# A change to a kernel

A Trainium2 kernel in raw Bass. Each change is traced through the code before it is run; then its result is given, and at the end why.

## The inputs

From the reference program:

~~~python
kernel_name = 'mk_gnn_resnorm_d2_gnn_r8_81a827'
~~~

The reference program's inputs, by name, type and shape:

~~~text
x: float32 [6250, 128]
src: int32 [100000]
dst: int32 [100000]
edge_attr_128: float32 [100000, 128]
edge_type_100: int32 [100000]
L0_gnn_fc_w: float32 [512, 128]
L0_gnn_attn: float32 [100, 4, 128]
L1_gnn_W: float32 [128, 128]
L1_gnn_b: float32 [128]
L1_gnn_a1_w: float32 [128]
L1_gnn_a1_b: float32 [1]
L1_gnn_a2_w: float32 [128]
L1_gnn_a2_b: float32 [1]
~~~

## The kernel

This version passes the check below. Parts that the changes do not touch are left out, as marked.

~~~python
from contextlib import ExitStack
import concourse.bass as bass
from concourse import mybir
ALU = mybir.AluOpType
ACT = mybir.ActivationFunctionType
AX = mybir.AxisListType
F32 = mybir.dt.float32
BF16 = mybir.dt.bfloat16
I32 = mybir.dt.int32
U16 = mybir.dt.uint16
F16 = mybir.dt.float16
F32R = mybir.dt.float32r
P = 128
N = 6250
E = 100000
NP = P * -(-N // P)
BN = 122
BMUL, BSHIFT = 2149, 18
NS = -(-N // BN)
NX = NS * BN
NLAST = N - (NS - 1) * BN
PMAIN = 112
CHUNKS = [(q, min(q + 8, NS)) for q in range(0, NS, 8)]
RUNS = [(0, 32), (32, 44), (44, NS)]
EARLY = RUNS[1][1]
TAIL = 48
BY_DVE = [q for q in range(NS) if (q % 4 == 3 if q < RUNS[0][1] else q % 2 == 1)]
BY_ACT = [q for q in range(NS) if q not in BY_DVE]
HC = 4
HCHUNKS = NS // HC
TG = 4
X_DVE = 3
GE = TG * P
G0 = 4 * -(-E // (4 * GE))
EP = G0 * GE
T0 = G0 * TG
HALF = T0 // 2
G1 = 8 * -(-(G0 + NS) // 8)
G1_LEAST = 8 * -(-G0 // 8)
T1 = G1 * TG
W = 64
NREL, NH = 100, 4
D4 = NH * P
SLOTS = 4
S1 = 8
LAG = 5
AHEAD = 5
I1_FIRST = G1_LEAST - 2 * 8 + AHEAD
D1 = 4
HROW = P + 2
HX = P + 3
OROW = P + 1
BIG = 1.0e30
SLOPE0, SLOPE1, EPS = 0.2, 0.01, 1e-5
J = 32
PARTS3 = 3
RSLOTS = 4
RLAG = 3
CH = -(-T1 // P)
NEAR_W = 5
NEAR_FIRST = 11
NEAR_PER = 4
NEAR_BACK = 0
NEAR_N = CH * P // (NEAR_PER * TG)
TS = CH * P * P
TRASH = 2 * TS
MAX_PASSES = max(-(-NP // W), GE // J)
PASS_IN = 16 * TG * G0 // SLOTS
PASS_SC = 16 * G0 // SLOTS
PAIR_BITS = 10
OH_ACT = list(range(5, NS, 6))
LOW_BITS = 12
def build(nc, x, x_t, e, src_pg, dst_pg, dst_g, rel_g, fcT, attn, WT, Wn, b, a1, a1b, a2, a2b, out):
    with ExitStack() as ctx:
        def sb(name, shape, dt=F32):
            return ctx.enter_context(nc.sbuf_tensor(name, shape, dt))
        def sem(name):
            return ctx.enter_context(nc.semaphore(name))
        def sems(name, n):
            return [sem(f"{name}{i}") for i in range(n)]
        base_dram = nc.dram_tensor("base_dram", (2, G0), I32).ap()
        table = nc.dram_tensor("sorted_edges", (TRASH + NS * J, 1), F32).ap()
        h_dram = nc.dram_tensor("h_rows", (NX + 1, HROW), F32).ap()
        h_blocks = h_dram[0:NX, :].rearrange("(b p) k -> p b k", p=BN)
        near_dram = nc.dram_tensor("near_records", (NEAR_N, P), I32).ap()
        near_row = near_dram.rearrange("m r -> (m r)")
        far_dram = nc.dram_tensor("far_rows", ((NEAR_N + 1) * P, HROW), F32).ap()
        loc_dram = nc.dram_tensor("sorted_sources", (TS // GE, GE), BF16).ap()
        iota_i = sb("iota_i", [P, 2 * P], I32)
        iota_row = sb("iota_row", [P, P])
        iota_ci = sb("iota_ci", [P, 1], I32)
        iota_col = sb("iota_col", [P, 1])
        neg_col = sb("neg_col", [P, 1])
        ident = sb("ident", [P, P])
        ident_b = sb("ident_b", [P, P], BF16)
        tri = sb("tri", [P, P])
        tri_b = sb("tri_b", [P, P], BF16)
        tri_high = sb("tri_high", [P, P], BF16)
        pair_col = sb("pair_col", [P, NS // 2], BF16)
        odd_b = sb("odd_b", [P, T0], BF16)
        neg_row = sb("neg_row", [P, NS])
        sel = sb("sel", [P, 2 * NS - 1], BF16)
        ones = sb("ones", [P, P])
        neg_big = sb("neg_big", [P, 1])
        eps_col = sb("eps_col", [P, 1])
        fc_sb = sb("fc_sb", [P, D4])
        at_p = sb("at_p", [NREL, 2, D4], F32R)
        w_out = sb("w_out", [P, P])
        wt_sb = sb("wt_sb", [P, HX])
# ... lines 110 to 162 left out
        msg = room[:, e_end:].rearrange("p (s u k) -> p s u k", s=2, u=TG)
        rel_sb = sb("rel_sb", [NREL, 2, GE], I32)
        rel_abs = sb("rel_abs", [NREL, GE])
        rel_oh = sb("rel_oh", [NREL, 2, GE], F32R)
        boh = sb("boh", [P, 2, TG, NS])
        joh = sb("joh", [P, 2, TG, J])
# ... lines 169 to 210 left out
        near_raw, near_dst = [w_flat[:, 2 * GE + j * P:2 * GE + (j + 1) * P].bitcast(I32) for j in (NEAR_W, NEAR_W + 1)]
        near_off, far_off = [rel_abs[:, j * NEAR_PER * NEAR_N:(j + 1) * NEAR_PER * NEAR_N].bitcast(I32) for j in range(2)]
        near_off_v, far_off_v = [f.rearrange("p (m c) -> p m c", c=NEAR_PER)[:, :, NEAR_PER - 1] for f in (near_off, far_off)]
        near_at = S1 * GE // 2 + SLOTS * GE
        near_bf, near_lo, near_in, near_b, far_idx = [
            accT[:, near_at + j * NEAR_N:near_at + (j + 1) * NEAR_N] for j in range(5)]
        spare = e_end + HROW
        near_pw, far_n = room[:, spare:spare + NEAR_W], room[:, spare + NEAR_W:spare + NEAR_W + 1]
        trips, far_col = [room[:, spare + NEAR_W + j:spare + NEAR_W + j + 1].bitcast(I32) for j in (1, 2)]
        near_b, far_idx = near_b.bitcast(I32), far_idx.bitcast(I32)
        neg_near = accT[:, near_at + 5 * NEAR_N:near_at + 13 * NEAR_N].rearrange("p (m w) -> p m w", w=8)
        near_gap = boh[:, :, :, :].rearrange("p s u k -> p (s u k)").bitcast(BF16)[:, 0:NEAR_W * P].rearrange(
            "p (w r) -> p w r", w=NEAR_W)
        loc_b = hs[:, :, :].rearrange("p a k -> p (a k)")[:, GE:GE + CH * P // 2].bitcast(BF16)
        loc_row = z[:, 1, :, :].rearrange("p a k -> p (a k)").bitcast(BF16).rearrange("p (s k) -> p s k", s=RSLOTS)
        at_f, at_r = z_flat[0:NREL, 0:D4], z_flat[0:NREL, D4:2 * D4]
        pos = [y_flat[:, 0:T0], z_flat[:, 0:T0]]
        hs_flat = hs[:, :, :].rearrange("p a k -> p (a k)")
# ... lines 229 to 234 left out
        both = z_flat[:, 0:CH * P].bitcast(I32)
        near_sd = sd.rearrange("p (m r) -> p m r", r=NEAR_PER * TG)[:, :, NEAR_PER * TG - 1]
        near_both = both.rearrange("p (m r) -> p m r", r=NEAR_PER * TG)[:, :, NEAR_PER * TG - 1]
        msg_flat = msg[:, :, :, :].rearrange("p s u k -> p (s u k)")
# ... lines 239 to 242 left out
        before = accT[0:NS, 2 * GE:2 * GE + T0]
# ... lines 244 to 254 left out
        FP = [ctx.enter_context(nc.psum_tensor(f"FP{i}", [P, 2, 512], F32)) for i in range(2)]
        WP = [ctx.enter_context(nc.psum_tensor(f"WP{i}", [P, 512], F32)) for i in range(2)]
        def turned(q):
            return FP[q // HC % 2][0:BN, 0, q % HC * P:(q % HC + 1) * P]
        def h_raw(q):
            bank = (FP[q // HC % 2][0:BN, 1, :], WP[q // HC % 2][0:BN, :])[q % HC // 2]
            return bank[:, q % 2 * HX:(q % 2 + 1) * HX]
        EPS_T = ctx.enter_context(nc.psum_tensor("EP", [P, 512], F32))
        AP_ = ctx.enter_context(nc.psum_tensor("AP", [P, 512], F32))
        def rows_of(k):
            return FP[k % 2][:, 0, :]
        def back_of(k):
            return (EPS_T[:, 0:2 * TG * PARTS3], FP[0][:, 1, 0:2 * TG * PARTS3])[k % 2]
        near_p = WP[1][:, 0:HROW]
        def is_near(g):
            return g % NEAR_PER == NEAR_PER - 1 and g >= NEAR_FIRST
        def near_count(g):
            return g - (NEAR_FIRST - NEAR_PER)
        def sums_of(k):
            return (AP_[:, 0:OROW], FP[1][:, 1, 0:OROW])[k % 2]
# ... lines 275 to 329 left out
        sp_turn = sem("sp_turn")
# ... lines 331 to 353 left out
        near_out, near_loaded, far_loaded = e_in[0], e_in[1], e_in[2]
# ... lines 355 to 408 left out
        NLOADS = 12
        def pass_count(eng):
            eng.wait_ge(s_passes, 1)
            return eng.value_load(passes[0:1, 0:1], min_val=1, max_val=MAX_PASSES)
        def group_count(eng):
            eng.wait_ge(s_count, 1)
            return eng.value_load(more_groups[0:1, 0:1], min_val=0, max_val=G1 - G1_LEAST)
        def landed(g, k):
            return 16 * TG + (g - k) * (6 if is_near(k + 2 * S1) else 8)
        def trip_count(eng):
            eng.wait_ge(s_trips, 1)
            return eng.value_load(trips[0:1, 0:1], min_val=1, max_val=NEAR_N)
        def meet(eng, p):
            eng.sem_inc(pass_end, 1)
            eng.wait_ge(pass_go, p + 1)
            eng.sem_inc(meet_turn, 1)
        block = ctx.enter_context(nc.Block())
        @block.sync
        def _(sp):
# ... lines 428 to 454 left out
            def group(g, k, lead):
                if not lead:
                    sp.wait_ge(f_done, 2 * (g - SLOTS + 1))
                sp.dma_start(e_sb[:, k % SLOTS, :, :],
                             e[bass.ds(g * P, P), :].rearrange("p (u k) -> p u k", u=TG)).then_inc(e_in[k % SLOTS], 16)
                if k >= 2 or not lead:
                    sp.wait_ge(rel_absd, g - 1)
                sp.dma_start(rel_sb[:, k % 2, :],
                             rel_g[bass.ds(g, 1), :].to_broadcast([NREL, GE])).then_inc(rel_in[k % 2], 16)
            with sp.Fori(0, pass_count(sp)) as p:
                for k in range(SLOTS):
# ... lines 466 to 468 left out
                for k in range(SLOTS):
                    sp.wait_ge(sc_in[k], PASS_SC * (p + 1))
                    sp.sem_inc(sp_turn, 1)
                sp.wait_ge(pass_end, 4)
                for signal in (*pass_sems, pass_end):
                    sp.sem_clear(signal)
                sp.sem_inc(pass_go, 1)
            for side_of in range(2):
                sp.dma_start(tab[:, side_of, :].rearrange("p (c r) -> p c r", r=P),
                             table[side_of * TS:(side_of + 1) * TS, :].rearrange("(c p r) k -> p c (r k)", p=P, r=P)
                             ).then_inc(s_srt, 16)
            def sources(g, k, lead):
                if not lead:
                    sp.wait_ge(mT_ready, g - RSLOTS + 1)
                sp.dma_start(loc_row[:, k % RSLOTS, :],
                             loc_dram[bass.ds(g, 1), :].to_broadcast([P, GE])).then_inc(loc_in[k % RSLOTS], 16)
            for c in range(HCHUNKS):
                sp.wait_ge(n_hb, HC * (c + 1))
                sp.dma_start(h_blocks[0:PMAIN, HC * c:HC * (c + 1), :],
                             h_sb[0:PMAIN, HC * c:HC * (c + 1), 0:HROW]).then_inc(h_out, 16)
                if c == HCHUNKS // 2:
                    sp.wait_ge(s_loc, 1)
                    sp.dma_start(loc_dram.rearrange("g (u r) -> (g u) r", r=P).rearrange("(c p) r -> p c r", p=P),
                                 loc_b.rearrange("p (c r) -> p c r", r=P)).then_inc(loc_out, 16)
                    sp.dma_start(near_dram.rearrange("(c a) r -> a c r", c=CH),
                                 loc_i[NEAR_PER * TG - 1:P:NEAR_PER * TG, :].rearrange("p (c r) -> p c r", r=P)).then_inc(near_out, 16)
            sp.wait_ge(loc_out, 16)
            sp.wait_ge(near_out, 16)
            for k in range(RSLOTS):
                sources(k, k, True)
            n_trips = trip_count(sp)
            sp.sem_inc(far_put, 16)
            with sp.Fori(0, n_trips) as j:
                sp.wait_ge(far_landed, j * 16 + 16)
                sp.dma_start(far_dram[bass.ds(j * P + P, P), :], far_got).then_inc(far_put, 16)
                sp.wait_ge(far_put, j * 16 + 32)
                sp.sem_inc(sp_turn, 1)
            def near_records(g):
                if not isinstance(g, int) or g > NEAR_FIRST:
                    sp.wait_ge(near_shifted, g - NEAR_FIRST)
                sp.dma_start(near_raw[0:BN, :],
                             near_row[bass.ds((g - (NEAR_PER - 1)) * (P // NEAR_PER), P)].rearrange("(o r) -> o r", o=1)
                             .to_broadcast([BN, P])).then_inc(near_loaded, 16)
            def far_row(g):
                r = sp.value_load(far_off[0:1, bass.ds(g, 1)], min_val=0, max_val=NEAR_N * P)
                if not isinstance(g, int) or g > NEAR_FIRST:
                    sp.wait_ge(near_added, g - NEAR_FIRST)
                sp.dma_start(far_rows, far_dram[bass.ds(r, P), :]).then_inc(far_loaded, 16)
            def near_loads(g, k, base):
                if is_near(base + k + 2):
                    near_records(g + 2)
                if is_near(base + k - NEAR_BACK):
                    far_row(g - NEAR_BACK)
            more = group_count(sp)
            for g in range(RSLOTS, G1_LEAST - S1):
                sources(g, g % S1, False)
                near_loads(g, g % S1, g - g % S1)
            with sp.Fori(G1_LEAST - S1, sp.snap(more + (G1_LEAST - S1 + 1)), S1) as i:
                for k in range(S1):
                    sources(i + k, k, False)
                    near_loads(i + k, k, G1_LEAST - S1)
            sp.wait_ge(h_out, 16 * HCHUNKS)
            sp.wait_ge(h_small, 16 * HCHUNKS)
            for q0, q1 in CHUNKS:
                full = min(q1, NS - 1)
                sp.wait_ge(fin_act, sum(q < q1 for q in BY_ACT))
                sp.wait_ge(fin_dve, sum(q < q1 for q in BY_DVE))
                sp.dma_start(out[q0 * BN:full * BN, :].rearrange("(b p) k -> p b k", p=BN)[0:PMAIN, :, :],
                             xn[0:PMAIN, q0:full, :]).then_inc(s_out, 16)
            sp.dma_start(out[(NS - 1) * BN:N, :], xn[0:NLAST, NS - 1, :]).then_inc(s_out, 16)
            sp.wait_ge(s_out, 16 * (len(CHUNKS) + 1))
        @block.gpsimd
        def _(pool):
            pool.iota(iota_i[:, :], pattern=[[1, 2 * P]], base=0, channel_multiplier=0).then_inc(s_iota, 1)
            pool.iota(iota_ci[:, :], pattern=[[0, 1]], base=0, channel_multiplier=1).then_inc(s_iota, 1)
            pool.memset(zero, 0.0).then_inc(s_clear, 1)
            pool.memset(one_row[:, :], 1.0).then_inc(s_clear, 1)
            pool.memset(off[:, :], 0.0).then_inc(s_clear, 1)
            pool.memset(pos[0], 0.0).then_inc(s_clear, 1)
            pool.memset(s1t[:, :], 0.0).then_inc(s_clear, 1)
            pool.wait_ge(s_const, 2)
            pool.memset(pos[1], 0.0).then_inc(s_clear, 1)
            pool.wait_ge(s_filled, 48)
            def group(g, k, lead):
                if not lead:
                    pool.wait_ge(agg_done, g - SLOTS + 1)
                    pool.sem_inc(pool_turn, 1)
                for u in range(TG):
                    pool.indirect_dma_start(xg[:, k, u, 0:P], None, x[:, :], bass.IndirectOffsetOnAxis(
                        ap=pk[:, g, u:u + 1], axis=0)).then_inc(xg_in[k], 16)
            def scatter(g, k, lead):
                pool.wait_ge(r_copied, g + 1)
                if k:
                    pool.wait_ge(sc_in[k - 1], PASS_SC * p + 16 + (g - k) * 4)
                elif not lead:
                    pool.wait_ge(sc_in[SLOTS - 1], PASS_SC * p + g * 4)
                pool.sem_inc(pool_turn, 1)
                pool.indirect_dma_start(table[:, :], bass.IndirectOffsetOnAxis(ap=spot_i[:, g:g + 1], axis=0),
                                        runs[:, k, :], None).then_inc(sc_in[k], 16)
            with pool.Fori(0, pass_count(pool)) as p:
                for k in range(SLOTS):
                    group(k, k, True)
                    if k >= RLAG:
                        scatter(k - RLAG, k - RLAG, True)
                for g in range(SLOTS, G0):
                    group(g, g % SLOTS, False)
                    scatter(g - RLAG, (g - RLAG) % SLOTS, False)
# ... lines 576 to 588 left out
            def group1(g, k, lead):
                if not lead:
                    pool.wait_ge(step_done, g - S1 + 5)
                    pool.sem_inc(pool_turn, 1)
                for u in range(TG - is_near(g)):
                    pool.indirect_dma_start(hg[k][:, u, :], None, h_dram[:, :], bass.IndirectOffsetOnAxis(
                        ap=sd[:, g * TG + u:g * TG + u + 1], axis=0)).then_inc(g_in[k], 16)
            def late_group1(g, k):
                pool.wait_ge(i1_ready, g - (I1_FIRST - 1))
                pool.wait_ge(step_done, g - S1 + 5)
                pool.sem_inc(pool_turn, 1)
                for u in range(TG - is_near(k + 2 * S1)):
                    pool.indirect_dma_start(hg[k][:, u, :], None, h_dram[:, :], bass.IndirectOffsetOnAxis(
                        ap=idx1[:, k, u:u + 1], axis=0)).then_inc(g_in[k], 16)
            more = group_count(pool)
            for k in range(S1):
                group1(k, k, True)
                if k == 1:
                    n_trips = trip_count(pool)
                    with pool.Fori(0, n_trips) as j:
                        pool.wait_ge(far_picked, j + 1)
                        pool.sem_inc(pool_turn, 1)
                        pool.indirect_dma_start(far_got, None, h_dram[:, :], bass.IndirectOffsetOnAxis(
                            ap=far_col[:, 0:1], axis=0)).then_inc(far_landed, 16)
            for g in range(S1, I1_FIRST):
                group1(g, g % S1, False)
            for g in range(I1_FIRST, G1_LEAST - S1):
                late_group1(g, g % S1)
            with pool.Fori(G1_LEAST - S1, pool.snap(more + (G1_LEAST - S1 + 1)), S1) as i:
                for k in range(S1):
                    late_group1(i + k, k)
# ... lines 620 to 627 left out
        def _(act):
# ... lines 629 to 652 left out
            def relation(g, k, lead):
                act.wait_ge(rel_in[k % 2], 16 + (g - k % 2) * 8)
                if not (lead and k == 0):
                    act.wait_ge(rel_ready, g)
                nc.scalar.activation(rel_abs[:, :], rel_sb[:, k % 2, :], ACT.Abs,
                                     bias=neg_col[0:NREL, :]).then_inc(rel_absd, 1)
                act.wait_ge(rel_absd, g + 1)
                if k >= 2 or not lead:
                    act.wait_ge(w_done, TG * (g - 1))
                nc.scalar.activation(rel_oh[:, k % 2, :], rel_abs[:, :], ACT.Relu, bias=1.0,
                                     scale=-1.0).then_inc(rel_ready, 1)
            def copy(g, k, lead, u):
                act.wait_ge(w_done, TG * g + u + 1)
                if u % 2 == 0 and not (lead and 2 * k + u // 2 < 2):
                    act.wait_ge(z_done, 2 * g + u // 2 - 1)
                nc.scalar.activation(w_sb[:, u // 2, u % 2, :], WP[u % 2][:, :], ACT.Copy).then_inc(w_copied, 1)
            def blocks(g, k, lead):
                if k >= 2 or not lead:
                    act.wait_ge(r_done, g - 1)
                for u in range(TG):
                    ins = nc.scalar.activation(boh[:, k % 2, u, :],
                                               onehot[:, :, bass.ds(g * TG + u, 1)].rearrange("p b o -> p (b o)"),
                                               ACT.Identity, bias=0.0, scale=pay[:, bass.ds(g * TG + u, 1)])
                ins.then_inc(boh_ready, 1)
            def window_gap(g, k, lead):
                if not (lead and k == 0):
                    act.wait_ge(doh_ready, g)
                for u in range(TG):
                    ins = nc.scalar.activation(win_gap[:, u, :], iota_row[:, 0:W], ACT.Abs,
                                               bias=dloc[:, g * TG + u:g * TG + u + 1], scale=-1.0)
                ins.then_inc(gap_made, 1)
            def window(g, k, lead):
                act.wait_ge(gap_made, g + 1)
                if k >= 2 or not lead:
                    act.wait_ge(agg_done, g - 1)
                nc.scalar.activation(doh[:, k % 2, :, :], win_gap[:, :, :], ACT.Relu, bias=1.0,
                                     scale=-1.0).then_inc(doh_ready, 1)
            def compact(g, k, lead):
                act.wait_ge(r_done, g + 1)
                if not lead:
                    act.wait_ge(sc_in[k], PASS_SC * p + 16 + (g - k - SLOTS) * 4)
                nc.scalar.activation(runs[:, k, :], EPS_T[0:NS, 0:J], ACT.Copy).then_inc(r_copied, 1)
            def step(g, k, lead, left=SLOTS):
                blocks(g, k, lead)
                copy(g, k, lead, 0)
                window_gap(g, k, lead)
                copy(g, k, lead, 1)
                if left > 1:
                    relation(g + 1, (k + 1) % SLOTS, lead and k < SLOTS - 1)
                copy(g, k, lead, 2)
                window(g, k, lead)
                copy(g, k, lead, 3)
                compact(g, k, lead)
# ... lines 706 to 733 left out
            def idx(g, k):
                act.wait_ge(g_in[k], landed(g - S1, k))
                nc.scalar.activation(idx1[:, k, :], sd[:, bass.ds(g * TG, TG)], ACT.Copy).then_inc(i1_ready, 1)
            def block_s1(g, k, lead):
                if not lead:
                    act.wait_ge(step_done, g - S1 + 2)
                nc.scalar.activation(mparts[:, k, 0, :], s1_parts[:, bass.ds(g, 1), :].rearrange("p o c -> p (o c)"),
                                     ACT.Copy).then_inc(s1_ready, 1)
            def penalty(g, k, lead):
                act.wait_ge(mT_ready, g + 1)
                if k >= SLOTS or not lead:
                    act.wait_ge(v_done, g - 3)
                nc.scalar.activation(pen[:, k % SLOTS, :], mT[:, k % SLOTS, :], ACT.Identity, bias=neg_big[:, :],
                                     scale=BIG).then_inc(pen_ready, 1)
            def decays(g, k, lead):
                act.wait_ge(m_ready, g + 1)
                if k >= SLOTS or not lead:
                    act.wait_ge(st_ready, g - 3)
                nc.scalar.activation(decay[:, k % SLOTS:k % SLOTS + 1], dm[:, k % SLOTS:k % SLOTS + 1], ACT.Exp).then_inc(decay_ready, 1)
            def probs(g, k, lead):
                act.wait_ge(ed_ready, g + 1)
                if k >= 2 or not lead:
                    act.wait_ge(h_scaled, TG * (g - 1))
                nc.scalar.activation(pr[:, k % 2, :], ed[:, k % 2, :], ACT.Exp).then_inc(pr_ready, 1)
            def scale(g, k, lead):
                act.wait_ge(pr_ready, g + 1)
                for u in range(TG):
                    nc.scalar.activation(hg[k][:, u, 0:P + 1], hg[k][:, u, 0:P + 1], ACT.Identity, bias=0.0,
                                         scale=pr[:, k % 2, u:u + 1]).then_inc(h_scaled, 1)
            def near_onehot(g, k):
                act.wait_ge(near_shifted, near_count(g))
                for w in range(NEAR_W):
                    ins = nc.scalar.activation(near_gap[0:BN, w, :], near_dst[0:BN, :], ACT.Abs,
                                               bias=neg_near[0:BN, :, :].rearrange("p m w -> p (m w)")[:, bass.ds((g - (NEAR_PER - 1)) * (8 // NEAR_PER) + w, 1)])
                ins.then_inc(near_gapped, NEAR_PER)
                act.wait_ge(near_gapped, near_count(g))
                if not isinstance(g, int) or g > NEAR_FIRST:
                    act.wait_ge(near_done, g - NEAR_FIRST)
                nc.scalar.activation(near_oh[0:BN, :, :], near_gap[0:BN, :, :], ACT.Relu, bias=1.0,
                                     scale=-1.0).then_inc(near_hot, NEAR_PER)
            def step1(g, k, lead, ahead=True, near=True):
                if near and is_near(k + 5 + (0 if lead else 2 * S1)):
                    near_onehot(g + 5, k)
                if ahead:
                    penalty(g + 2, (k + 2) % S1, lead and k < S1 - 2)
                if not (lead and k < 2):
                    probs(g - 2, (k - 2) % S1, lead)
                    scale(g - 2, (k - 2) % S1, lead)
                if not (lead and k == 0):
                    decays(g - 1, (k - 1) % S1, lead)
# ... lines 784 to 805 left out
            def deviations(c):
                q0, q1 = RUNS[c]
                act.wait_ge(n_var, c + 1)
                nc.scalar.activation(rstd[:, q0:q1], mv[:, q0:q1, 1], ACT.Sqrt,
                                     bias=eps_col[0:BN, :]).then_inc(n_std, 1)
            def normal(q):
                nc.scalar.activation(xn[:, q, :], xn[:, q, :], ACT.Identity, bias=nmr[:, q:q + 1],
                                     scale=rstd[:, q:q + 1]).then_inc(fin_act, 1)
# ... lines 814 to 841 left out
        def _(pe):
# ... lines 843 to 894 left out
            def aggregate(g, k, lead):
                pe.wait_ge(x_added, g + 1)
                pe.wait_ge(doh_ready, g + 1)
                if not (lead and k == 0):
                    pe.wait_ge(acc_done, g)
                for u in range(TG):
                    pe.matmul(AP_[:, 0:W], msg[:, k % 2, u, :], doh[:, k % 2, u, :], start=(u == 0), stop=False)
                for u in range(X_DVE, TG):
                    mm = pe.matmul(AP_[:, 0:W], xg[:, k, u, 0:P], doh[:, k % 2, u, :], start=False,
                                   stop=(u == TG - 1))
                mm.then_inc(agg_done, 1)
            def compact(g, k, lead):
                pe.wait_ge(joh_ready, g + 1)
                pe.wait_ge(boh_ready, g + 1)
                if not (lead and k == 0):
                    pe.wait_ge(r_copied, g)
                for u in range(TG):
                    mm = pe.matmul(EPS_T[0:NS, 0:J], boh[:, k % 2, u, :], joh[:, k % 2, u, :],
                                   start=(u == 0), stop=(u == TG - 1))
                mm.then_inc(r_done, 1)
            def group(g, k, lead):
                products(g, k, lead, 0)
                products(g, k, lead, 1)
                if not (lead and k < 2):
                    aggregate(g - 2, (k - 2) % SLOTS, lead)
                products(g, k, lead, 2)
                products(g, k, lead, 3)
                compact(g, k, lead)
# ... lines 923 to 960 left out
            pe.wait_ge(near_base, 2)
            pe.matmul(WP[1][:, NEAR_N:NEAR_N + 1], ones[:, :], far_n[:, :], start=True, stop=True).then_inc(near_rep, 1)
            pe.wait_ge(s_trips, 1)
            def rows(g, k, lead):
                pe.wait_ge(g_in[k], landed(g, k))
                if not lead and is_near(k + 2 * S1):
                    pe.wait_ge(near_added, near_count(g))
                if k >= 2 or not lead:
                    pe.wait_ge(v_done, g - 1)
                for u in range(TG):
                    mm = pe.matmul(rows_of(k)[:, u * P:(u + 1) * P], hg[k][:, u, P + 1:P + 2].to_broadcast([P, P]),
                                   ident[:, :], start=True, stop=True)
                return mm
            def back(g, k, lead):
                pe.wait_ge(m_ready, g + 1)
                pe.wait_ge(s1_ready, g + 1)
                if k >= 2 or not lead:
                    pe.wait_ge(sm_read, g - 1)
                for u in range(TG):
                    mm = pe.matmul(back_of(k)[:, u * 2 * PARTS3:(u + 1) * 2 * PARTS3], mT[:, k % SLOTS, u * P:(u + 1) * P],
                                   mparts[:, k, :, :].rearrange("p c a -> p (c a)"), start=True, stop=True)
                return mm
            def attend(g, k, lead):
                pe.wait_ge(spots_ready, g + 1)
                pe.wait_ge(h_scaled, TG * (g + 1))
                if k >= 2 or not lead:
                    pe.wait_ge(st_ready, g - 1)
                for u in range(TG):
                    mm = pe.matmul(sums_of(k), spots[k % 4][:, u, :], hg[k][:, u, 0:P + 1],
                                   start=(u == 0), stop=(u == TG - 1))
                return mm
            def near_gather(g):
                r = pe.value_load(near_off[0:1, bass.ds(g, 1)], min_val=0, max_val=(NS - NEAR_W) * HX)
                pe.wait_ge(near_hot, near_count(g))
                if not isinstance(g, int) or g > NEAR_FIRST:
                    pe.wait_ge(near_added, g - NEAR_FIRST)
                for w in range(NEAR_W):
                    mm = pe.matmul(near_p, near_oh[0:BN, w, :], arena[0:BN, bass.ds(r + w * HX, HROW)],
                                   start=(w == 0), stop=(w == NEAR_W - 1))
                mm.then_inc(near_done, NEAR_PER)
            def step1(g, k, lead, ahead=True, near=True):
                if ahead:
                    rows(g + 2, (k + 2) % S1, lead and k < S1 - 2)
                mm = back(g, k, lead)
                if not (lead and k < 3):
                    mm = attend(g - 3, (k - 3) % S1, lead)
                mm.then_inc(step_done, 1)
                if near and is_near(k + 4 + (0 if lead else 2 * S1)):
                    near_gather(g + 4)
# ... lines 1010 to 1025 left out
        def _(dve):
            v = nc.vector
            steps = [0]
            def link(ins):
                steps[0] += 1
                ins.then_inc(dve_step, 1)
                dve.wait_ge(dve_step, steps[0])
# ... lines 1033 to 1061 left out
            for q in [q for q in range(NS) if q not in OH_ACT]:
                v.tensor_scalar(onehot[:, q, :], bk_b[:, :], float(q), None, ALU.is_equal).then_inc(s_oh, 1)
                if q == NS // 2:
                    dve.wait_ge(s_win, 16)
# ... lines 1066 to 1110 left out
            link(v.tensor_tensor(passes[:, :], passes[:, :], run_passes[:, :], ALU.max))
            v.tensor_scalar(shift[:, :], passes[:, :], float(J), float(J), ALU.mult, ALU.subtract).then_inc(s_passes, 1)
            dve.wait_ge(s_passes, 1)
            link(v.scalar_tensor_tensor(first[:, :], first[:, :], shift[0:NS, 0:1], trash[:, :], ALU.add, ALU.subtract))
# ... lines 1115 to 1138 left out
            v.tensor_scalar(start_b[:, :], start_b[:, :], -2.0 * BIG, BIG, ALU.mult, ALU.add)
            v.tensor_scalar(blk_i[:, :], blk_f[:, :], float(OROW), None, ALU.mult).then_inc(s_blk, 1)
            link(v.tensor_scalar(live[:, :], blk_f[:, :], float(NS), None, ALU.is_lt))
            link(v.tensor_reduce(n_live[:, :], live[:, :], AX.X, ALU.add))
            link(v.tensor_scalar(more_groups[:, :], n_live[:, :], float(S1 - 1), None, ALU.add))
            link(v.tensor_scalar(more_groups[:, :], more_groups[:, :], S1.bit_length() - 1, S1.bit_length() - 1,
                                 ALU.arith_shift_right, ALU.logical_shift_left))
            v.tensor_scalar(more_groups[:, :], more_groups[:, :], G1_LEAST, None, ALU.subtract).then_inc(s_count, 1)
            def members_of(m):
                if m >= 4:
                    dve.wait_ge(s_picked, m - 3)
                v.tensor_scalar(in_pair[m // 2 % 2], pair_b, float(m), None, ALU.is_equal).then_inc(s_member, 1)
            members_of(0)
            for m in range(NS // 2):
# ... lines 1153 to 1173 left out
            def records(g, k, lead):
                if not (lead and k < 2):
                    dve.wait_ge(r_done, g - 1)
                v.tensor_tensor(joh[:, k % 2, :, :], iota_row[:, 0:J].rearrange("p (o w) -> p o w", o=1)
                                .to_broadcast([P, TG, J]),
                                rank[:, bass.ds(g * TG, TG)].rearrange("p (u o) -> p u o", o=1)
                                .to_broadcast([P, TG, J]), ALU.is_equal).then_inc(joh_ready, 1)
            def accumulate(g, k, lead):
                r = dve.value_load(base_rep[0:1, bass.ds(g, 1)], min_val=0, max_val=NP)
                dve.wait_ge(agg_done, g + 1)
                if not (lead and k == 0):
                    dve.wait_ge(acc_done, g)
                v.tensor_tensor(accT[:, bass.ds(r, W)], accT[:, bass.ds(r, W)], AP_[:, 0:W],
                                ALU.add).then_inc(acc_done, 1)
            def weigh_pair(g, k, lead, h):
                dve.wait_ge(f_done, 2 * g + h + 1)
                dve.wait_ge(w_copied, TG * g + 2 * h + 2)
                if not (lead and k == 0):
                    dve.wait_ge(y_done, g)
                v.tensor_tensor(z[:, h, :, :], FP[h][:, :, :], w_sb[:, h, :, :], ALU.mult).then_inc(z_done, 1)
            def slope(g, k, lead):
                dve.wait_ge(z_done, 2 * g + 2)
                if not (lead and k == 0):
                    dve.wait_ge(hs_done, g)
                v.scalar_tensor_tensor(y[:, :, :, :], z[:, :, :, :], SLOPE0, z[:, :, :, :], ALU.mult,
                                       ALU.max).then_inc(y_done, 1)
            def halve(g, k, lead):
                dve.wait_ge(y_done, g + 1)
                if not (lead and k == 0):
                    dve.wait_ge(msg_ready, g)
                v.tensor_tensor(hs[:, :, :], y_all[:, :, 0:D4 // 2], y_all[:, :, D4 // 2:D4],
                                ALU.add).then_inc(hs_done, 1)
            def finish(g, k, lead):
                dve.wait_ge(hs_done, g + 1)
                if not (lead and k < 2):
                    dve.wait_ge(agg_done, g - 1)
                v.tensor_tensor(msg[:, k % 2, :, :], hs[:, :, 0:P], hs[:, :, P:2 * P],
                                ALU.add).then_inc(msg_ready, 1)
            def add_x(g, k, lead):
                dve.wait_ge(msg_ready, g + 1)
                dve.wait_ge(xg_in[k], PASS_IN * p + 16 * TG + (g - k) * 16)
                dve.sem_inc(dve_turn, 1)
                v.tensor_tensor(msg[:, k % 2, 0:X_DVE, :], msg[:, k % 2, 0:X_DVE, :], xg[:, k, 0:X_DVE, 0:P],
                                ALU.add).then_inc(x_added, 1)
# ... lines 1218 to 1230 left out
            with dve.Fori(0, pass_count(dve)) as p:
# ... lines 1232 to 1239 left out
                dve.wait_ge(gap_made, G0)
                v.tensor_scalar(dloc[:, :], dloc[:, :], float(W), None, ALU.subtract).then_inc(win_step, 1)
                dve.wait_ge(joh_ready, G0)
                v.tensor_scalar(rank[:, :], rank[:, :], float(J), None, ALU.add).then_inc(win_step, 1)
                v.tensor_scalar(spot[:, :], spot[:, :], float(J), None, ALU.subtract).then_inc(win_step, 1)
                v.tensor_scalar(left[:, :], left[:, :], float(J), None, ALU.add).then_inc(win_step, 1)
                dve.wait_ge(win_step, 7 * p + 4)
                v.scalar_tensor_tensor(spot_m[:, :], left[:, :], 0.0, spot[:, :], ALU.is_gt,
# ... lines 1248 to 1252 left out
                for k in range(SLOTS):
                    dve.wait_ge(sc_in[k], PASS_SC * (p + 1))
                    dve.sem_inc(dve_turn, 1)
                v.tensor_scalar(spot_i[:, :], spot_m[:, :], trash[:, 0:1], None, ALU.add).then_inc(win_step, 1)
                dve.wait_ge(win_step, 7 * p + 7)
                meet(dve, p)
            def moments(first, end):
                for q in range(first, end):
                    ins = v.bn_stats(stats[:, q, :], xn[:, q, :])
                link(ins)
                for q in range(first, end):
                    ins = v.bn_aggr(mv[:, q, :], stats[:, q, :])
                ins.then_inc(n_var, 1)
            def rates(n, run):
                dve.wait_ge(n_std, n)
                link(v.reciprocal(rstd[:, run], rstd[:, run]))
                v.scalar_tensor_tensor(nmr[:, run], mv[:, run, 0], -1.0, rstd[:, run], ALU.mult,
                                       ALU.mult).then_inc(n_rs, 1)
# ... lines 1271 to 1305 left out
            dve.wait_ge(t_cast, 1)
            v.tensor_scalar(sd, both, 8, None, ALU.arith_shift_right).then_inc(s_dec, 1)
            link(v.tensor_scalar(ss, both, 255, P - 1, ALU.bitwise_and, ALU.bitwise_xor))
            dve.wait_ge(s_loc, 1)
            dve.wait_ge(near_out, 16)
            v.tensor_copy(ssf, ss).then_inc(s_ssf, 1)
            dve.wait_ge(n_s1t, 1)
            v.tensor_copy(s1t[:, 0:BN], EPS_T[0:NS, 0:BN]).then_inc(n_s1c, 1)
            dve.wait_ge(n_s1g, 1)
            v.tensor_copy(WP[0][:, 0:P], iota_row[:, :])
            v.tensor_copy(WP[0][:, P:P + 1], iota_col[:, :])
            v.memset(top[:, :], -BIG)
            link(v.tensor_copy(s1g[:, :], AP_[:, 0:G1]))
            link(v.tensor_copy(s1_parts[:, :, 0], s1g[:, :]))
            link(v.tensor_tensor(s1_rest, s1g[:, :], s1_parts[:, :, 0], ALU.subtract))
            link(v.tensor_copy(s1_parts[:, :, 1], s1_rest))
            link(v.tensor_tensor(s1_rest, s1_rest, s1_parts[:, :, 1], ALU.subtract))
            v.tensor_copy(s1_parts[:, :, 2], s1_rest).then_inc(l1_ready, 1)
            dve.wait_ge(l1_ready, 1)
            dve.wait_ge(s_dec, 1)
            link(v.tensor_scalar(near_b[:, :], near_sd, BMUL, None, ALU.mult))
            link(v.tensor_scalar(near_b[:, :], near_b[:, :], BSHIFT, None, ALU.arith_shift_right))
            link(v.tensor_scalar(near_b[:, :], near_b[:, :], NS - NEAR_W, None, ALU.min))
            v.tensor_copy(near_bf[:, :], near_b[:, :]).then_inc(near_base, 1)
            v.memset(near_off[:, :], 0)
            v.memset(far_off[:, :], 0)
            link(v.tensor_scalar(near_pw[:, :], iota_row[:, 0:NEAR_W], float(-BN), iota_col[:, 0:1], ALU.mult,
                                 ALU.subtract))
            v.tensor_scalar(near_off_v, near_b[0:NREL, :], HX, None, ALU.mult)
            dve.wait_ge(near_rep, 1)
            link(v.tensor_scalar(near_bf[:, :], WP[1][:, 0:NEAR_N], float(BN), None, ALU.mult))
            v.tensor_tensor(near_lo[:, :], near_sd, near_bf[:, :], ALU.subtract)
            link(v.tensor_tensor(neg_near[:, :, 0:NEAR_W],
                                 near_pw[:, :].rearrange("p (o w) -> p o w", o=1).to_broadcast([P, NEAR_N, NEAR_W]),
                                 near_bf[:, :].rearrange("p (m o) -> p m o", o=1).to_broadcast([P, NEAR_N, NEAR_W]),
                                 ALU.subtract))
            link(v.tensor_scalar(near_in[:, :], near_lo[:, :], float(NEAR_W * BN), None, ALU.is_lt))
            link(v.scalar_tensor_tensor(near_in[:, :], near_lo[:, :], 0.0, near_in[:, :], ALU.is_ge, ALU.mult))
            link(v.scalar_tensor_tensor(near_in[:, :], near_both, 0.0, near_in[:, :], ALU.is_gt, ALU.is_gt))
            link(v.tensor_reduce(far_n[:, :], near_in[:, :], AX.X, ALU.add))
            dve.sem_inc(near_base, 1)
            link(v.scalar_tensor_tensor(near_lo[:, :], near_sd, float(-NX), near_in[:, :], ALU.add, ALU.mult))
            v.tensor_scalar(far_idx[:, :], near_lo[:, :], float(NX), None, ALU.add)
            dve.wait_ge(near_rep, 2)
            link(v.tensor_scalar(far_n[:, :], WP[1][:, NEAR_N:NEAR_N + 1], 1.0, None, ALU.min))
            v.tensor_scalar(far_off_v, iota_row[0:NREL, 1:NEAR_N + 1], far_n[0:NREL, 0:1], float(P), ALU.mult, ALU.mult)
            link(v.tensor_scalar(trips[:, :], far_n[:, :], float(NEAR_N - 1), 1.0, ALU.mult, ALU.add))
            dve.sem_inc(s_trips, 1)
            def members(g, k, lead):
                dve.wait_ge(loc_in[k % RSLOTS], 16 + (g - k % RSLOTS) * (16 // RSLOTS))
                v.tensor_tensor(mT[:, k % SLOTS, :], loc_row[:, k % RSLOTS, :], WP[0][:, P:P + 1].to_broadcast([P, GE]),
                                ALU.is_equal).then_inc(mT_ready, 1)
            def update(g, k, lead):
                r = dve.value_load(blk_i[0:1, bass.ds(g, 1)], min_val=0, max_val=NS * OROW)
                dve.wait_ge(step_done, g + 5)
                dve.wait_ge(decay_ready, g + 1)
                if not (lead and k == 0):
                    dve.wait_ge(st_ready, g)
                v.scalar_tensor_tensor(o_all[:, bass.ds(r, OROW)], o_all[:, bass.ds(r, OROW)], decay[:, k % SLOTS:k % SLOTS + 1],
                                       sums_of(k), ALU.mult, ALU.add).then_inc(st_ready, 1)
            def edge_parts(g, k, lead):
                dve.wait_ge(step_done, g + 2)
                v.tensor_reduce(sm[:, :, :], back_of(k).rearrange("p (u c a) -> p u c a", c=2, a=PARTS3), AX.X,
                                ALU.add).then_inc(sm_read, 1)
            def edge_sum(g, k, lead, at):
                dve.wait_ge(sm_read, g + 1)
                v.tensor_tensor(el[:, 0, :], sm[:, :, 0],
                                hg_all[:, bass.ds(at, 1), :, P + 1].rearrange("p o u -> p (o u)"),
                                ALU.add).then_inc(edge_summed, 1)
            def edge_lrelu(g, k, lead):
                dve.wait_ge(edge_summed, g + 1)
                v.scalar_tensor_tensor(el[:, 1, :], el[:, 0, :], SLOPE1, el[:, 0, :], ALU.mult,
                                       ALU.max).then_inc(edge_sloped, 1)
            def edge_shift(g, k, lead):
                dve.wait_ge(edge_sloped, g + 1)
                if k >= 2 or not lead:
                    dve.wait_ge(pr_ready, g - 1)
                v.tensor_tensor(ed[:, k % 2, :], el[:, 1, :], sm[:, :, 1], ALU.subtract).then_inc(ed_ready, 1)
            def maximum(g, k, lead):
                dve.wait_ge(pen_ready, g + 1)
                dve.wait_ge(step_done, g if not lead or k else 1)
                dve.sem_inc(dve_turn, 1)
                v.tensor_tensor_reduce(junk[:, :], pen[:, k % SLOTS, :], rows_of(k), 1.0, -BIG, ALU.add, ALU.max,
                                       vmax[:, :]).then_inc(v_done, 1)
            def max_old(g, k, lead):
                if k >= 1 or not lead:
                    dve.wait_ge(m_ready, g)
                v.tensor_tensor(top_old[:, :], top[:, :], start_b[:, bass.ds(g, 1)].to_broadcast([P, 2]),
                                ALU.min).then_inc(old_ready, 1)
            def max_raw(g, k, lead):
                dve.wait_ge(v_done, g + 1)
                dve.wait_ge(old_ready, g + 1)
                v.scalar_tensor_tensor(top[:, 0:1], vmax[:, :], s1g[:, bass.ds(g, 1)], top_old[:, 0:1], ALU.add,
                                       ALU.max).then_inc(raw_ready, 1)
            def part(at, j):
                return mparts[:, bass.ds(at, 1), 1, j:j + 1].rearrange("p o a -> p (o a)")
            def max_lrelu(g, k, lead, at):
                dve.wait_ge(raw_ready, g + 1)
                v.scalar_tensor_tensor(top[:, 1:2], top[:, 0:1], SLOPE1, top[:, 0:1], ALU.mult, ALU.max)
                v.scalar_tensor_tensor(part(at, 0), top[:, 0:1], SLOPE1, top[:, 0:1], ALU.mult,
                                       ALU.max).then_inc(top_ready, 1)
            def max_rest(g, k, lead, at):
                dve.wait_ge(top_ready, g + 1)
                if k >= SLOTS or not lead:
                    dve.wait_ge(decay_ready, g - 3)
                v.tensor_tensor(rest[:, :], top[:, 1:2], part(at, 0), ALU.subtract)
                v.tensor_tensor(part(at, 1), top[:, 1:2], part(at, 0), ALU.subtract)
                v.tensor_tensor(dm[:, k % SLOTS:k % SLOTS + 1], top_old[:, 1:2], top[:, 1:2], ALU.subtract).then_inc(rest_ready, 1)
            def max_out(g, k, lead, at):
                dve.wait_ge(rest_ready, g + 1)
                v.tensor_tensor(part(at, 2), rest[:, :], part(at, 1), ALU.subtract).then_inc(m_ready, 1)
            dve.wait_ge(s_ssf, 1)
            def spread(g, k, lead):
                v.tensor_tensor(spots[k % 4], WP[0][:, 0:P].rearrange("p (o w) -> p o w", o=1).to_broadcast([P, TG, P]),
                                ssf[:, bass.ds(g * TG, TG)].rearrange("p (u o) -> p u o", o=1)
                                .to_broadcast([P, TG, P]), ALU.is_equal).then_inc(spots_ready, 1)
            def near_shift(g):
                dve.wait_ge(near_loaded, near_count(g) * (16 // NEAR_PER))
                if not isinstance(g, int) or g > NEAR_FIRST:
                    dve.wait_ge(near_gapped, g - NEAR_FIRST)
                v.tensor_scalar(near_dst[0:BN, :], near_raw[0:BN, :], 8, None,
                                ALU.arith_shift_right).then_inc(near_shifted, NEAR_PER)
            def near_add(g, at):
                dve.wait_ge(near_done, near_count(g))
                dve.wait_ge(far_loaded, near_count(g) * (16 // NEAR_PER))
                dve.wait_ge(step_done, g - 3)
                v.tensor_tensor(hg_all[:, bass.ds(at, 1), TG - 1, :].rearrange("p o k -> p (o k)"), near_p, far_rows,
                                ALU.add).then_inc(near_added, NEAR_PER)
            def step1(g, k, lead, at, edge_at, ahead=True, near=2, near_slot=None):
                prev = None if lead and k < 2 else (g - 2, (k - 2) % S1, lead)
# ... lines 1436 to 1461 left out
            def weights(q0, q1):
                link(v.tensor_scalar(rstd[:, q0:q1], o_sb[:, q0:q1, P], 1.0e-30, None, ALU.max))
                link(v.reciprocal(rstd[:, q0:q1], rstd[:, q0:q1]))
# ... lines 1465 to 1484 left out
            def normal(q):
                v.tensor_scalar(xn[:, q, :], xn[:, q, :], rstd[:, q:q + 1], nmr[:, q:q + 1], ALU.mult,
                                ALU.add).then_inc(fin_dve, 1)
            mine = [[q for q in BY_DVE if q0 <= q < q1] for q0, q1 in RUNS]
            more = group_count(dve)
            tail = dve.snap(more + (G1_LEAST - TAIL))
            members(0, 0, True)
            members(1, 1, True)
            for k in range(S1):
                step1(k, k, True, k, k - 2)
            for g in range(S1, G1_LEAST - TAIL - S1):
                step1(g, g % S1, False, g % S1, (g - 2) % S1)
            with dve.Fori(G1_LEAST - TAIL - S1, dve.snap(more + (G1_LEAST - TAIL - S1 + D1 + 1)), D1) as i:
                half = dve.snap(i & (S1 - D1))
                other = dve.snap(S1 - 2 - half)
                for k in range(D1):
                    step1(i + k, k, False, half + k, half + (k - 2) if k >= 2 else other + k, True, 2,
# ... lines 1502 to 1529 left out
            def average(q0, q1):
                weights(q0, q1)
                for q in range(q0, q1):
                    ins = v.scalar_tensor_tensor(xn[:, q, :], o_sb[:, q, 0:P], rstd[:, q:q + 1], xn[:, q, :],
                                                 ALU.mult, ALU.add)
                link(ins)
                moments(q0, q1)
            dve.wait_ge(st_ready, dve.snap(more + G1_LEAST))
            average(*RUNS[2])
            rates(3, slice(*RUNS[2]))
# ... lines 1540 to 1542 left out
def kernel(x, src, dst, edge_attr_128, edge_type_100, L0_gnn_fc_w, L0_gnn_attn, L1_gnn_W, L1_gnn_b, L1_gnn_a1_w,
# ... lines 1544 to 1572 left out
    args = [nc.dram_tensor(k, a.shape, mybir.dt.from_np(a.dtype), kind="ExternalInput").ap()
            for k, a in arrays.items()]
    args.append(nc.dram_tensor("out_x2", (N, P), F32, kind="ExternalOutput").ap())
# ... lines 1576 to 1579 left out
~~~

## The check

Each version is built for the chip and then run in the instruction-level simulator with its race detector on. The run must end, and the outputs must be finite and agree with the reference within bounds. A version can fail by a data race, a semaphore race, a deadlock, NaN or inf, wrong values, a read of memory that it has not written, or a refusal by the build. The simulator fills memory that was never written with NaN and refuses most reads of bytes that still belong to an earlier tile.

## Change 1, to the kernel above

~~~diff
--- before.py
+++ after.py
@@ -58,9 +58,9 @@
 RLAG = 3
 CH = -(-T1 // P)
 NEAR_W = 5
-NEAR_FIRST = 11
-NEAR_PER = 4
-NEAR_BACK = 0
+NEAR_FIRST = 9
+NEAR_PER = 2
+NEAR_BACK = 1
 NEAR_N = CH * P // (NEAR_PER * TG)
 TS = CH * P * P
 TRASH = 2 * TS
@@ -527,6 +527,7 @@
                 for k in range(S1):
                     sources(i + k, k, False)
                     near_loads(i + k, k, G1_LEAST - S1)
+            far_row(sp.snap(more + (G1_LEAST - 1)))
             sp.wait_ge(h_out, 16 * HCHUNKS)
             sp.wait_ge(h_small, 16 * HCHUNKS)
             for q0, q1 in CHUNKS:
@@ -1348,7 +1349,7 @@
             v.tensor_scalar(far_idx[:, :], near_lo[:, :], float(NX), None, ALU.add)
             dve.wait_ge(near_rep, 2)
             link(v.tensor_scalar(far_n[:, :], WP[1][:, NEAR_N:NEAR_N + 1], 1.0, None, ALU.min))
-            v.tensor_scalar(far_off_v, iota_row[0:NREL, 1:NEAR_N + 1], far_n[0:NREL, 0:1], float(P), ALU.mult, ALU.mult)
+            v.tensor_scalar(far_off_v, iota_i[0:NREL, 1:NEAR_N + 1], far_n[0:NREL, 0:1], float(P), ALU.mult, ALU.mult)
             link(v.tensor_scalar(trips[:, :], far_n[:, :], float(NEAR_N - 1), 1.0, ALU.mult, ALU.add))
             dve.sem_inc(s_trips, 1)
             def members(g, k, lead):
~~~

### Trace

1. Hunks in order.
 - Constants: `NEAR_FIRST` 11→9, `NEAR_PER` 4→2, `NEAR_BACK` 0→1. These reach `is_near`, `near_count`, `landed`, `NEAR_N`, the near/far buffers in `accT` and `rel_abs`, `near_dram`, `far_dram`, and the near_*/far_* semaphores.
 - SP gains `far_row(sp.snap(more + (G1_LEAST - 1)))` after its loop.
 - The `far_off_v` input moves from `iota_row` to `iota_i`.

2. Sizes. G0=196, NS=52, G1_LEAST=200, G1=248, T1=992, CH=8, so `NEAR_N` goes 64→128. `near_off`/`far_off` take 2·128=256 columns each, 512 in all, which is the width of `rel_abs`. In `accT` the near area runs from 4096 to 4096+13·128=5760; the allocation line is left out, but node columns need about 6272. `near_gap` needs 640 bf16 and `boh` holds 832. WP[1] column 128 lies inside 512. `loc_i[7:128:8]` gives 16 rows × 8 = 128 records. These fit.

3. Is the `iota_i` operand sound? Columns 1:129 would overrun the 128-wide `iota_row`; `iota_i` is [P, 256] int32, written by `pool.iota` at the start. VectorE converts integers to fp32, and the largest product, 128·128=16384, is exact. `far_dram` has 129·128 rows, so offset 16384 plus 128 ends exactly at its end. No printed later write of `iota_i` exists.

4. Counts. `near_count(9)=2`, `near_count(11)=4`, and increments are `NEAR_PER`=2. DMA waits are count·8: 16, then 32. Slot 1: g=1 adds 64, g=9 adds 48, and `landed(9,1)`=64+8·6=112. Slot 7: g=7 gives 64, g=15 gives 112. Even slots add 64 each. Every non-lead odd group is ≥9, so the `2 * S1` tests agree with `is_near(g)`.

5. Indices. For g=9, the record offset is 8·64=512, record 4; `neg_near` offset is 8·4=32, also record 4; `near_off_v` puts record 4 at column 4·2+1=9. For g=247 the record offset is 246·64=15744, still in range.

6. SP's far rows: does any drop out? Unrolled, g=10 issues `far_row(9)`, and g=190 issues 189. The loop at 192 issues 191, 193, 195, 197; the next trip begins with 199. The final trip stops at more+197, and the added line supplies more+199. None is missing or doubled.

7. Extra record: the last k=7 satisfies `is_near(201)` and issues `near_records(more+201)`. Its wait is `near_shifted` ≥ more+192, which the shift of more+199 reaches. The read begins at most at 248·64=15872 and ends at 16000, below 16384. It writes `near_raw` after its last needed reader. Whether the tail reuses those `w_flat` bytes is in omitted aliases.

8. Can the SP order deadlock? Before `far_row(g)`, SP passes `near_records(g+2)`, needing shift(g), and `sources(g+1)`, needing `mT_ready` ≥ g-2. Initially, `near_records(9)` follows `sources(7)`, needing only 4 members. `far_row(11)` needs near_add(9), which needs gather(9) on PE after step 5 and `far_row(9)`, already issued. In the middle, gather(101) at PE step 97 waits near_add(99), which `rows(99)` in that same step already requires. The shift's exact DVE position is left out; the printed dependencies form no cycle.

9. Is `near_gap` overwritten while the previous Relu reads it? Onehots now sit two ACT steps apart, with no `near_hot` wait before the Abs. Between them `scale` waits `pr_ready` for a later `probs` activation. The Trainium skill on PSUM calls ScalarE's queue strict FIFO, and this own-engine completion wait follows the Relu. That closes it. `near_oh` waits `near_done`; `near_dst` waits `near_gapped`; `far_rows` and `near_p` wait `near_added`.

10. The hg slot: near_add(9) writes slot 1, u=3. `step_done` ≥ 6 means PE steps 0–4 finished, and attend(1) was in step 4. The old reader is gone. near_add(17) waits 14 and attend(9) was in step 12, so reuse stays safe.

11. Remaining places: DVE's `near_slot` argument inside the four-step loop and the near flags of the last trips are left out. Two near groups now fall in each `D1` body, so a slot expression fit for only one would misplace a tile. Printed lines show no such expression, and no verdict can rest on it.

12. Weighing: no printed fault is certain. The riskiest new access is the closing far row, paired by the added SP line and guarded by `near_added`. The omitted slot and tail flags remain the main risk; the forecast is a pass.

Verdict before the run: it passes the check (chance of passing: 69 in 100).

### Result

The version failed with a semaphore race.

~~~text
SemaphoreRace: The program ends on core 0 but no engine of the core is ordered after these semaphore increments. Wait for each on core 0 before the program ends (a plain Pool drain also waits for Pool's own DMAs):
  semaphore $141 e_in1: SP (I-3108) (incremented it to 1616)
~~~

## Trying a fix

The message names `e_in1`, which is `near_loaded`, and an SP increment to 1616, with nothing at the program's end ordered after it. At 16 per load, 1616 is 101 loads, from record 9 to record 209, so `more` is 8 and the last group is 207. With `NEAR_PER = 2`, `is_near(base + k + 2)` also holds at the last k=7, which issues `near_records(more + 201)`; with 4 it did not. Step 7 saw this load but not its missing waiter. The last needed `near_shift`, of 207, waits only for 200·8 = 1600. If the extra load is kept, the repair must order the end after it. A wait on SP for (209-7)·8 = 1616 does so without altering the order of loads inside the loop. The added `far_row` is consumed by group 207's `near_add`.

~~~diff
--- before.py
+++ after.py
@@ -529,4 +529,5 @@
                     near_loads(i + k, k, G1_LEAST - S1)
             far_row(sp.snap(more + (G1_LEAST - 1)))
+            sp.wait_ge(near_loaded, near_count(sp.snap(more + (G1_LEAST + 1))) * (16 // NEAR_PER))
             sp.wait_ge(h_out, 16 * HCHUNKS)
             sp.wait_ge(h_small, 16 * HCHUNKS)
~~~

SP now waits for all 101 loads before it goes on to the output, and the count follows `more`, so it matches any number of groups. It cannot wait forever, since every load counted has been issued. The message lists only this semaphore. What remains is a possible clash of the extra write to `near_raw` with a tail user of the same bytes in omitted lines, or a numeric failure that the race hid. A pass is likely. Chance of passing: 88 in 100.

The patched version passed the check.

The pass confirms that the missing wait caused the report. That the total follows `more` for other group counts is read from the code, since the run had one value of `more`; the patched version was not run on a chip. The patch cures the fault, since SP now ends only after the extra record has landed. It keeps the whole change and also the unused load. Another place to mend is `near_loads`, where the load for `more+201` could be left unissued; that was not run.

## Why change 1 failed

The rule comes from the message: before the program ends, some engine of the core must be ordered after each DMA's semaphore increment. The Trainium skill on DMA adds that only the full count means that all the data has landed.

The old constants protected these lines: 201 % 4 is 1, so `is_near` was false at the last `k` = 7, and the last load was that of `more+199`, which has a shift to wait for it.

Harm on a chip is not shown: no printed line reads the extra record, and it was not run there.

The trace in hindsight. Step 7 went wrong by omission. It found the load: "the last k=7 satisfies `is_near(201)` and issues `near_records(more+201)`", and checked its issue wait and source range, which hold. It never asked who waits for the load's own increment. Comparing `near_count(g) * (16 // NEAR_PER)` in `near_shift` at group `more+199` with the total posted shows a gap of one 16. After the closing far row, the SP waits name only `h_out`, `h_small`, `fin_act`, `fin_dve` and `s_out`.

Step 12 went wrong in its weighing and forecast: the message bore out a fault that the printed loads and waits already pointed to, so "no printed fault is certain" came from a count that was never made. It named the closing far row as the riskiest access, but the far rows' loads balance their waits, while the near records' did not. Steps 7 and 11 left the tail's reuse of bytes and the `near_slot` argument to omitted lines; the patched version passed without a change to either.

To carry over. When a change to a period or look-ahead makes a loop issue more prefetches than are consumed, compare the DMA semaphore's final total with the largest value any engine waits for, besides checking that the extra transfer is in range.
